# A change to a kernel

A Trainium2 kernel in Tile for eight cores. Each change is traced through the code before it is run; then its result is given, and at the end why.

## The inputs

From the reference program:

~~~python
kernel_name = 'mk_adj_ffn_d2_adj_r2_845830'
~~~

The reference program's inputs, by name, type and shape, before any split over the cores:

~~~text
x: bfloat16 [2048, 256]
adj: bfloat16 [2048, 2048]
L0_gnn_Wgcn1: bfloat16 [256, 256]
L0_gnn_bgcn1: bfloat16 [256]
L0_gnn_Wgcn12: bfloat16 [256, 256]
L0_gnn_bgcn12: bfloat16 [256]
L0_ffn_Wg: bfloat16 [256, 16]
L0_ffn_bg: bfloat16 [16]
L0_ffn_W1: bfloat16 [16, 256, 1024]
L0_ffn_b1: bfloat16 [16, 1024]
L0_ffn_W2: bfloat16 [16, 1024, 256]
L0_ffn_b2: bfloat16 [16, 256]
L0_ffn_gamma: bfloat16 [256]
L0_ffn_beta: bfloat16 [256]
L1_gnn_W: bfloat16 [256, 256]
L1_ffn_Wg: bfloat16 [256, 8]
L1_ffn_W1: bfloat16 [8, 256, 1024]
L1_ffn_b1: bfloat16 [8, 1024]
L1_ffn_W2: bfloat16 [8, 1024, 256]
L1_ffn_b2: bfloat16 [8, 256]
~~~

## The kernel

This version passes the check below.

~~~python
from concourse import bass, mybir
from concourse.masks import make_identity
BF = mybir.dt.bfloat16
F32 = mybir.dt.float32
I32 = mybir.dt.int32
A = mybir.AluOpType
AF = mybir.ActivationFunctionType
ET = mybir.EngineType
G = [list(range(8))]
CORES = ("core_a", "core_b", "hbm")
EPS = 1e-5
LOW, HIGH = -3.0e38, 3.0e38
LAYERS = {
    "L0": (16, 2, [(0, 0, 48), (1, 0, 48), (0, 48, 32), (1, 48, 32)], 80),
    "L1": (8, 1, [(0, 0, 48), (0, 48, 48), (0, 96, 32)], 128),
}
OPTIONAL = {"L0": {2: 0, 3: 1}, "L1": {2: 0}}
def input_shard_spec():
    s2 = (CORES, None)
    return {"x": s2, "adj": s2}
def float_bits(v):
    import struct
    return struct.unpack("<i", struct.pack("<f", v))[0]
def kernel(tc, ins, outs):
    nc = tc.nc
    with (
        tc.sbuf_pool(name="cst", bufs=1) as cst,
        tc.sbuf_pool(name="wk", bufs=2) as wk,
        tc.psum_pool(name="pmm", bufs=7) as pmm,
        tc.psum_pool(name="pwm", bufs=1) as pwm,
        tc.manual_schedule(engines={ET.PE, ET.DVE, ET.Activation, ET.SP}),
    ):
        def mm(shape, dt=F32):
            return pmm.tile(shape, dt, tag="mm", name="mm")
        def sb(shape, dt=F32, name=None):
            return cst.tile(shape, dt, name=name)
        x0 = sb([128, 2, 256], BF, "x0")
        nc.sync.dma_start(out=x0[:], in_=ins["x"].rearrange("(h p) d -> p h d", p=128))
        ad = [sb([128, 2, 512], BF, f"ad{c}") for c in range(4)]
        for c in range(4):
            nc.sync.dma_start(out=ad[c][:], in_=ins["adj"][:, c * 512:(c + 1) * 512].rearrange("(h p) j -> p h j", p=128))
        def wload(name):
            w = sb([128, 2, 256], BF, "w_" + name)
            nc.sync.dma_start(out=w[:], in_=ins[name].rearrange("(k p) d -> p k d", p=128))
            return w
        def bcast(name, n):
            t = sb([128, n], BF, "b_" + name)
            nc.sync.dma_start(out=t[:], in_=ins[name].rearrange("(o n) -> o n", o=1).broadcast_to([128, n]))
            return t
        wg1 = wload("L0_gnn_Wgcn1")
        gb1 = sb([1, 256], BF, "gb1")
        nc.sync.dma_start(out=gb1[:], in_=ins["L0_gnn_bgcn1"].rearrange("(o n) -> o n", o=1))
        wg2 = wload("L0_gnn_Wgcn12")
        gb2 = bcast("L0_gnn_bgcn12", 256)
        wgr = {}
        for L in LAYERS:
            E = LAYERS[L][0]
            wgr[L] = sb([128, 2, E], BF, "wg" + L)
            nc.sync.dma_start(out=wgr[L][:], in_=ins[L + "_ffn_Wg"].rearrange("(k p) e -> p k e", p=128))
        pid = nc.sync.partition_id()
        w1s = {L: sb([128, v[1], 2, 1024], BF, "w1" + L) for L, v in LAYERS.items()}
        w2s = {L: sb([128, v[1], 8, 256], BF, "w2" + L) for L, v in LAYERS.items()}
        def load_w1(L):
            el = LAYERS[L][1]
            for l in range(el):
                nc.sync.dma_start(out=w1s[L][:, l], in_=ins[L + "_ffn_W1"][bass.ds(pid * el + l, 1)].rearrange("e (k p) n -> p (e k) n", p=128))
        def load_w2(L, after):
            el = LAYERS[L][1]
            nc.gpsimd.tensor_copy(w2s[L][0:1, 0, 0, 0:1], after)
            nc.sync.dma_start(out=w2s[L][:], in_=ins[L + "_ffn_W2"][bass.ds(pid * el, el)].rearrange("e (m p) d -> p e m d", p=128))
        load_w1("L0")
        bg = bcast("L0_ffn_bg", 16)
        b1r, b2s = {}, {}
        for L, (E, el, _, _) in LAYERS.items():
            b1r[L] = sb([8 * el, 128], BF, "b1r" + L)
            for l in range(el):
                nc.sync.dma_start(out=b1r[L][8 * l:8 * l + 8, :],
                                  in_=ins[L + "_ffn_b1"][bass.ds(pid * el + l, 1), :].rearrange("e (m p) -> (e m) p", p=128))
            b2s[L] = sb([E, 256], BF, "b2" + L)
            nc.sync.dma_start(out=b2s[L][:], in_=ins[L + "_ffn_b2"][:, :])
        wgl = wload("L1_gnn_W")
        gam = bcast("L0_ffn_gamma", 256)
        bet = bcast("L0_ffn_beta", 256)
        wz = sb([128, 512], BF, "wz")
        nc.vector.memset(wz[:], 1.0)
        ones = wz[:, :128]
        idb = sb([128, 128], BF, "idb")
        make_identity(nc, idb[:])
        mhalf = sb([128, 4], F32, "mhalf")
        nc.vector.memset(mhalf[:], -0.5)
        idf = sb([128, 128], F32, "idf")
        nc.vector.tensor_copy(idf[:], idb[:])
        cmean = sb([128, 128], F32, "cmean")
        nc.vector.memset(cmean[:], 1.0 / 256)
        tri = sb([128, 128], BF, "tri")
        nc.gpsimd.memset(tri[:], 1.0)
        nc.gpsimd.affine_select(out=tri[:], in_=tri[:], compare_op=A.is_ge, fill=0.0, base=0,
                                pattern=[[1, 128]], channel_multiplier=-1)
        lgs = {L: sb([128, 2, v[0] + 6], F32, "lg" + L) for L, v in LAYERS.items()}
        for L in LAYERS:
            nc.vector.memset(lgs[L][:], LOW)
        pw = pwm.tile([128, 512], F32, name="pw")
        def warm(n, cols=512):
            for _ in range(n):
                nc.tensor.matmul(pw[:, :cols], ones, wz[:, :cols], start=True, stop=True)
        def tick(col, n):
            nc.tensor.matmul(pw[0:1, :16], col, idf[:, :16], start=True, stop=True)
            warm(n)
        def rsq(out, in_, n):
            nc.gpsimd.tensor_tensor(out, in_, mhalf[:, :n], A.pow)
        def stats(srcs, epsv, tag):
            st = wk.tile([128, 2, 6], F32, name="st")
            mv = wk.tile([128, 2, 2], F32, name="mv" + tag)
            ve = wk.tile([128, 2], F32, name="ve")
            rs = wk.tile([128, 2], F32, name="rs" + tag)
            for h in range(2):
                nc.vector.bn_stats(st[:, h], srcs[h])
            for h in range(2):
                nc.vector.bn_aggr(mv[:, h], st[:, h])
            if epsv is None:
                nc.vector.tensor_scalar(ve[:], mv[:, :, 1], EPS, None, A.add)
            else:
                nc.vector.tensor_tensor(ve[:], mv[:, :, 1], epsv, A.add)
            rsq(rs[:], ve[:], 2)
            return mv, rs
        def norm(out, src, mv, rs, h):
            nc.vector.tensor_scalar(out, src, mv[:, h, 0:1], rs[:, h:h + 1], A.subtract, A.mult)
        warm(6)
        AT = [sb([128, 2, 256], BF, f"AT{g}") for g in range(8)]
        pd = mm([128, 2])
        def at_group(g, eng):
            pt = mm([128, 2, 256], BF)
            for kk in range(2):
                for h in range(2):
                    o = (g % 2) * 256 + kk * 128
                    nc.tensor.transpose(pt[:, kk, h * 128:(h + 1) * 128], ad[g // 2][:, h, o:o + 128], idb[:])
            if eng == "v":
                nc.vector.tensor_copy(AT[g][:], pt[:])
            else:
                nc.scalar.copy(AT[g][:], pt[:])
        def deg_group(g):
            for h in range(2):
                for kk in range(2):
                    nc.tensor.matmul(pd[:, h:h + 1], AT[g][:, kk, h * 128:(h + 1) * 128], ones[:, 0:1],
                                     start=g == 0 and kk == 0 and h == 0, stop=g == 7 and kk == 1, skip_group_check=True)
        mv, rs = stats([x0[:, 0], x0[:, 1]], None, "a")
        at_group(0, "s")
        at_group(1, "s")
        hx = sb([128, 2, 256], BF, "hx")
        for h in range(2):
            norm(hx[:, h], x0[:, h], mv, rs, h)
        at_group(2, "v")
        at_group(3, "s")
        phx = mm([128, 2, 256], BF)
        for k in range(2):
            for h in range(2):
                nc.tensor.transpose(phx[:, k, h * 128:(h + 1) * 128], hx[:, h, k * 128:(k + 1) * 128], idb[:])
        hxT = sb([128, 2, 256], BF, "hxT")
        nc.vector.tensor_copy(hxT[:], phx[:])
        at_group(4, "v")
        deg_group(0)
        deg_group(1)
        at_group(5, "v")
        deg_group(2)
        deg_group(3)
        at_group(6, "s")
        at_group(7, "v")
        deg_group(4)
        deg_group(5)
        pS = [mm([128, 256]) for h in range(2)]
        for h in range(2):
            for k in range(2):
                nc.tensor.matmul(pS[h][:], hxT[:, k, h * 128:(h + 1) * 128], wg1[:, k], start=k == 0, stop=k == 1)
        deg_group(6)
        deg_group(7)
        degs = sb([128, 2, 2], F32, "degs")
        disb = sb([128, 2, 2], F32, "disb")
        dis, dis1 = disb[:, 0], disb[:, 1]
        nc.vector.tensor_copy(degs[:, 0], pd[:])
        rsq(dis, degs[:, 0], 2)
        nc.vector.tensor_scalar(degs[:, 1], pd[:], 1.0, None, A.add)
        def send_ag(name, parts, sb_out):
            with tc.collective(replica_groups=G, shared_outs=[t[:] for t in sb_out], sems=2) as cc:
                incs = [cc.remote_dma_broadcast_einops(sb_out[h][:], parts[h][:], remote_sem=cc.sems[h],
                                                       repeat="R p d -> S p R d") for h in range(2)]
                for h in range(2):
                    cc.wait_inc(cc.sems[h], incs[h], acquire=[sb_out[h][:]])
        def half_tiles(name, dt=F32):
            return [sb([128, 256], dt, f"{name}{h}") for h in range(2)]
        def ev_tiles(name):
            return [sb([128, 8, 256], BF, f"{name}{h}") for h in range(2)]
        wcs = {}
        for L in LAYERS:
            E = LAYERS[L][0]
            wf = sb([128, 2, E], F32, "wgf" + L)
            nc.scalar.copy(wf[:], wgr[L][:])
            wc = sb([128, 2, E], F32, "wgc" + L)
            pc = mm([128, E])
            for k in range(2):
                nc.tensor.matmul(pc[:], cmean[:], wf[:, k], start=k == 0, stop=k == 1)
            nc.vector.tensor_tensor(wc[:], wf[:], pc[:].unsqueeze(1).broadcast_to([128, 2, E]), A.subtract)
            wcs[L] = wc
        rdeg = sb([128, 2], F32, "rdeg")
        nc.vector.reciprocal(rdeg[:], degs[:, 0])
        s1 = half_tiles("s1", BF)
        nc.vector.tensor_scalar(s1[0][:], pS[0][:], dis[:, 0:1], None, A.mult)
        nc.scalar.activation(s1[1][:], pS[1][:], AF.Copy, scale=dis[:, 1:2])
        ev1 = ev_tiles("ev1")
        send_ag("g1", s1, ev1)
        pwt = mm([128, 2, 256], BF)
        for k in range(2):
            for d in range(2):
                nc.tensor.transpose(pwt[:, d, k * 128:(k + 1) * 128], wg2[:, k, d * 128:(d + 1) * 128], idb[:])
        w12T = sb([128, 2, 256], F32, "w12T")
        nc.scalar.copy(w12T[:], pwt[:])
        warm(2)
        rsq(dis1, degs[:, 1], 2)
        sdeg = sb([128, 2, 2], F32, "sdeg")
        nc.vector.tensor_tensor(sdeg[:, 0], degs[:, 0], dis, A.mult)
        xbs = half_tiles("xbs")
        for h in range(2):
            nc.vector.tensor_tensor(xbs[h][:], x0[:, h], gb2[:], A.add)
            nc.vector.tensor_scalar(xbs[h][:], xbs[h][:], sdeg[:, 0, h:h + 1], None, A.mult)
        pr = mm([1, 256])
        for h in range(2):
            nc.tensor.transpose(pr[:, h * 128:(h + 1) * 128], sdeg[:, 0, h:h + 1], idf[:])
        pwc = mm([128, 2, 16])
        for k in range(2):
            for d in range(2):
                nc.tensor.matmul(pwc[:, k], w12T[:, d, k * 128:(k + 1) * 128], wcs["L0"][:, d], start=d == 0, stop=d == 1)
        sdh = sb([1, 256], BF, "sdh")
        sdl = sb([1, 256], BF, "sdl")
        nc.vector.tensor_copy(sdh[:], pr[:])
        nc.vector.tensor_tensor(sdl[:], pr[:], sdh[:], A.subtract)
        def rows_T(rows):
            pt = [mm([128, 2, 128]) for h in range(2)]
            rT = [wk.tile([128, 2, 128], F32, name=f"rT{h}", bufs=1) for h in range(2)]
            for h in range(2):
                for k in range(2):
                    nc.tensor.transpose(pt[h][:, k], rows[h][:, k * 128:(k + 1) * 128], idf[:])
                nc.scalar.copy(rT[h][:], pt[h][:])
            return rT
        def rows_gate(L, pl, rT):
            for h in range(2):
                for k in range(2):
                    nc.tensor.matmul(pl[:, h], rT[h][:, k], wcs[L][:, k], start=h == 0 and k == 0, stop=False, skip_group_check=True)
        rT = rows_T(xbs)
        wch = sb([128, 2, 16], BF, "wch")
        wcl = sb([128, 2, 16], BF, "wcl")
        nc.vector.tensor_copy(wch[:], pwc[:])
        nc.vector.tensor_tensor(wcl[:], pwc[:], wch[:], A.subtract)
        epd = sb([128, 2, 2], F32, "epd")
        nc.vector.tensor_scalar(epd[:], degs[:], EPS, None, A.mult)
        nc.vector.tensor_tensor(sdeg[:, 1], degs[:, 1], dis1, A.mult)
        pz1 = [mm([128, 256]) for h in range(2)]
        for p in range(2):
            for r in range(8):
                for h in range(2):
                    nc.tensor.matmul(pz1[h][:], AT[r][:, p, h * 128:(h + 1) * 128], ev1[p][:, r],
                                     start=p == 0 and r == 0, stop=p == 1 and r == 7, skip_group_check=True)
            if p == 0:
                for h in range(2):
                    hs = slice(h * 128, (h + 1) * 128)
                    for sd in (sdh, sdl):
                        nc.tensor.matmul(pz1[h][:], sd[:, hs], gb1[:], start=False, stop=False, skip_group_check=True)
        h1 = half_tiles("h1", BF)
        nc.scalar.activation(h1[0][:], pz1[0][:], AF.Relu, scale=rdeg[:, 0:1])
        nc.vector.tensor_scalar(h1[1][:], pz1[1][:], rdeg[:, 1:2], 0.0, A.mult, A.max)
        load_w2("L0", ev1[1][0:1, 0, 0:1])
        ev2 = ev_tiles("ev2")
        send_ag("g2", h1, ev2)
        pz = [mm([128, 256]) for h in range(2)]
        pl = mm([128, 2, 16])
        rows_gate("L0", pl, rT)
        for h in range(2):
            nc.tensor.matmul(pz[h][:], idf[:], xbs[h][:], start=True, stop=False, skip_group_check=True)
        b1s = {}
        for L, (E, el, _, _) in LAYERS.items():
            pt = mm([128, 8 * el], BF)
            nc.tensor.transpose(pt[:], b1r[L][:], idb[:8 * el, :8 * el])
            b1s[L] = sb([128, 8 * el], F32, "b1" + L)
            nc.scalar.copy(b1s[L][:], pt[:])
        iot = {}
        starts = {}
        for v in LAYERS.values():
            for _, c0, cw in v[2]:
                starts[c0] = max(cw, starts.get(c0, 0))
        for c0, cw in starts.items():
            t = sb([128, cw, 8], BF, f"iota{c0}")
            nc.vector.memset(t[0:1, 0, 0:1], 0.0)
            nc.gpsimd.iota(t[:], pattern=[[1, cw], [0, 8]], base=1 + c0, channel_multiplier=0,
                           allow_small_or_imprecise_dtypes=True)
            iot[c0] = t
        slotg = sb([128, 8], F32, "slotg")
        nc.vector.memset(slotg[0:1, 0:1], 0.0)
        nc.gpsimd.iota(slotg[:], pattern=[[16, 8]], base=1, channel_multiplier=1, allow_small_or_imprecise_dtypes=True)
        blk = sb([128, 8], F32, "blk")
        nc.vector.memset(blk[:], -16.0)
        nc.gpsimd.affine_select(out=blk[:], in_=blk[:], compare_op=A.is_ge, fill=0.0, base=-16, pattern=[[-16, 8]],
                                channel_multiplier=1)
        sel = {}
        for L, (E, el, _, _) in LAYERS.items():
            for l in range(el):
                sp = sb([E, 8, 16], BF, f"sp{L}{l}")
                nc.scalar.copy(sp[:], idb[:E, l * 8:l * 8 + 8].unsqueeze(2).broadcast_to([E, 8, 16]))
                sg = sb([E, 8, 16], BF, f"sg{L}{l}")
                nc.scalar.copy(sg[:], idb[:E, :E].rearrange("p (r l) -> p l r", l=el)[:, l].unsqueeze(2).broadcast_to([E, 8, 16]))
                sel[L, l] = sp, sg
        def agg_T(ev, own, hook, fill):
            pa = [mm([128, 256]) for d in range(2)]
            warm(fill)
            aT = [wk.tile([128, 256], BF, name=f"aT{d}") for d in range(2)]
            for p in range(2):
                for dh in range(2):
                    for r in range(8):
                        nc.tensor.matmul(pa[dh][:], ev[p][:, r, dh * 128:(dh + 1) * 128], AT[r][:, p],
                                         start=p == 0 and r == 0, stop=p == 1 and r == 7, skip_group_check=True)
                if p == 0 and own is not None:
                    for dh in range(2):
                        for h in range(2):
                            nc.tensor.matmul(pa[dh][:, h * 128:(h + 1) * 128], own[h][:, dh * 128:(dh + 1) * 128], idb[:],
                                             start=False, stop=False, skip_group_check=True)
                    hook()
            nc.scalar.copy(aT[0][:], pa[0][:])
            nc.vector.tensor_copy(aT[1][:], pa[1][:])
            return aT
        def select(L, hook):
            E, el, units, cap = LAYERS[L]
            lg = lgs[L]
            m8 = wk.tile([128, 2, 8], F32, name="m8")
            mr = wk.tile([128, 2, E + 6], F32, name="mr" + L)
            mask = wk.tile([128, 2, E], BF, name="mask" + L)
            for h in range(2):
                nc.vector.max(m8[:, h], lg[:, h, :E])
            nc.vector.memset(m8[:, :, 2:8], LOW)
            for h in range(2):
                nc.vector.match_replace(mr[:, h], m8[:, h], lg[:, h], HIGH)
            nc.vector.tensor_tensor(mask[:], mr[:, :, :E], lg[:, :, :E], A.not_equal)
            hook(m8)
            pp = mm([128, 2, E])
            nc.tensor.matmul(pp[:, 0], tri[:], mask[:, 0], start=True, stop=True)
            nc.tensor.matmul(pp[:, 1], ones, mask[:, 0], start=True, stop=False)
            nc.tensor.matmul(pp[:, 1], tri[:], mask[:, 1], start=False, stop=True)
            pos = wk.tile([128, 2, el, 8], BF, name="pos" + L)
            nc.vector.tensor_tensor(pos[:], pp[:].rearrange("p h (d l) -> p h l d", l=el),
                                    mask[:].rearrange("p h (d l) -> p h l d", l=el), A.mult)
            return m8, mask, pos, pp
        def dispatch(L, pos, pp, f, mid):
            E, el, units, cap = LAYERS[L]
            nu = len(units)
            Ps, Xr, Xs = [], [], []
            for i, (l, c0, cw) in enumerate(units):
                Ps.append(wk.tile([128, 2, cw, 8], BF, name=f"P{i}", tag=f"P{i}", bufs=1))
                Xs.append(wk.tile([128, 8, 2 * cw + 2], BF, name=f"Xs{i}", tag=f"Xs{i}", bufs=1))
                Xr.append(sb([128, 8, 2 * cw + 2], BF, f"Xr{L}{i}"))
            with tc.collective(replica_groups=G, shared_outs=[t[:] for t in Xr], sems=nu) as cc:
                incs = []
                for i, (l, c0, cw) in enumerate(units):
                    for h in range(2):
                        nc.vector.tensor_tensor(Ps[i][:, h], iot[c0][:, :cw], pos[:, h, l].unsqueeze(1).broadcast_to([128, cw, 8]), A.is_equal)
                    nc.vector.tensor_copy(Xs[i][:, :, 2 * cw:], pp[:, 1].rearrange("p (d l) -> p l d", l=el)[:, l].unsqueeze(2).broadcast_to([128, 8, 2]))
                for i, (l, c0, cw) in enumerate(units):
                    if i == 2:
                        mid()
                    for k in range(2):
                        pxs = mm([128, cw, 8])
                        for h in range(2):
                            nc.tensor.matmul(pxs[:].rearrange("p c d -> p (c d)"), f[h][:, k * 128:(k + 1) * 128],
                                             Ps[i][:, h].rearrange("p c d -> p (c d)"), start=h == 0, stop=h == 1)
                        src = pxs[:].rearrange("p c d -> p d c")
                        dst = Xs[i][:, :, k * cw:(k + 1) * cw]
                        if i > 0 and k == 1:
                            nc.vector.tensor_copy(dst, src)
                        else:
                            nc.scalar.copy(dst, src)
                    incs.append(cc.remote_dma_broadcast_einops(Xr[i][:], Xs[i][:], remote_sem=cc.sems[i], rearrange="R p S f -> S p R f"))
                    if i > 0:
                        cc.wait_inc(cc.sems[i - 1], incs[i - 1], acquire=[Xr[i - 1][:]])
                cc.wait_inc(cc.sems[nu - 1], incs[nu - 1], acquire=[Xr[nu - 1][:]])
            pT = rows16_T(L, [pos[:, h].rearrange("p l d -> p (l d)") for h in range(2)], "pT")
            bp = mm([128, el, 256])
            for l in range(el):
                nc.tensor.matmul(bp[:, l], sel[L, l][0][:].rearrange("p r a -> p (r a)"), pT[:], start=True, stop=True)
            return bp, Xr
        def gate_exp(L, m8, nm, rs):
            E, el, units, cap = LAYERS[L]
            ex = wk.tile([128, 2, E], F32, name="ex" + L)
            sm = wk.tile([128, 2], F32, name="sm")
            for h in range(2):
                nc.scalar.activation(ex[:, h], lgs[L][:, h, :E], AF.Exp, bias=nm[:, h:h + 1],
                                     scale=1.0 if rs is None else rs[:, h:h + 1], accum_out=sm[:, h:h + 1])
            return ex, sm
        def gates(L, mask, ex, sm):
            E, el, units, cap = LAYERS[L]
            gt = wk.tile([128, 2, E], F32, name="gt" + L)
            rsm = wk.tile([128, 2], F32, name="rsm")
            nc.vector.reciprocal(rsm[:], sm[:])
            for h in range(2):
                nc.vector.scalar_tensor_tensor(gt[:, h], ex[:, h], rsm[:, h:h + 1], mask[:, h], A.mult, A.mult)
            gtb = wk.tile([128, 2, E], BF, name="gtb" + L)
            if L == "L1":
                tv = wk.tile([128, 2], F32, name="tv")
                nc.vector.reduce_sum(tv[:], gt[:], axis=mybir.AxisListType.X)
                nc.vector.tensor_scalar(tv[:], tv[:], 1e-6, None, A.add)
                nc.vector.reciprocal(tv[:], tv[:])
                for h in range(2):
                    nc.vector.tensor_scalar(gtb[:, h], gt[:, h], tv[:, h:h + 1], None, A.mult)
            else:
                nc.vector.tensor_copy(gtb[:], gt[:])
            return gtb
        def rows16_T(L, halves, name):
            E = LAYERS[L][0]
            pgt = mm([E, 256], BF)
            for h in range(2):
                nc.tensor.transpose(pgt[:, h * 128:(h + 1) * 128], halves[h], idb[:])
            gT = wk.tile([E, 256], BF, name=name + L)
            nc.scalar.copy(gT[:], pgt[:])
            return gT
        def gated_selection(L, bp, gtb):
            E, el, units, cap = LAYERS[L]
            copy = nc.scalar.copy if L == "L0" else nc.vector.tensor_copy
            ps = wk.tile([128, el, 256], BF, name="ps" + L, bufs=1)
            gs = wk.tile([128, el, 256], BF, name="gs" + L, bufs=1)
            made = []
            def first():
                copy(ps[:], bp[:])
                made.append(rows16_T(L, [gtb[:, h] for h in range(2)], "gT"))
            def second():
                bg = mm([128, el, 256])
                for l in range(el):
                    nc.tensor.matmul(bg[:, l], sel[L, l][1][:].rearrange("p r a -> p (r a)"), made[0][:], start=True, stop=True)
                copy(gs[:], bg[:])
            GTs, parts = [], []
            for i, (l, c0, cw) in enumerate(units):
                nq = cw // 16
                GT = wk.tile([128, nq, 256], BF, name=f"GT{i}", tag=f"GT{i}", bufs=1)
                for q in range(nq):
                    def part(l=l, q=q, g=c0 // 16 + q, GT=GT):
                        nc.vector.scalar_tensor_tensor(GT[:, q], ps[:, l], slotg[:, g:g + 1], gs[:, l], A.is_equal, A.mult)
                    parts.append(part)
                GTs.append(GT)
            return GTs, parts, first, second, made
        def overflow(L, cnt, pos, gtb, f, res, act):
            E, el, units, cap = LAYERS[L]
            n = nc.values_load(cnt[127:128, 0:1].bitcast(I32), min_val=0, max_val=float_bits(512.0))
            with tc.If(n > float_bits(cap + 0.5)):
                with tc.sbuf_pool(name="ov" + L, bufs=1) as ov:
                    over = ov.tile([128, 2, E], F32, name="over", bufs=1)
                    for h in range(2):
                        nc.vector.scalar_tensor_tensor(over[:, h].rearrange("p (d l) -> p l d", l=el), pos[:, h], cap + 0.5,
                                                       gtb[:, h].rearrange("p (d l) -> p l d", l=el), A.is_gt, A.mult)
                    fT = ov.tile([128, 2, 256], BF, name="fT", bufs=1)
                    pwb = pw[:].bitcast(BF)
                    for k in range(2):
                        for h in range(2):
                            o = k * 256 + h * 128
                            nc.tensor.transpose(pwb[:, o:o + 128], f[h][:, k * 128:(k + 1) * 128], idb[:])
                    nc.vector.tensor_copy(fT[:].rearrange("p k t -> p (k t)"), pwb[:, :512])
                    br = ov.tile([8 * E, 128], BF, name="br", bufs=1)
                    nc.sync.dma_start(out=br[:], in_=ins[L + "_ffn_b1"].rearrange("e (m p) -> (e m) p", p=128))
                    nc.tensor.transpose(pwb[:, :8 * E], br[:], idb[:8 * E, :8 * E])
                    ba = ov.tile([128, 8 * E], F32, name="ba", bufs=1)
                    nc.vector.tensor_copy(ba[:], pwb[:, :8 * E])
                    with tc.For_i(0, E, 1) as e:
                        we1 = ov.tile([128, 2, 1024], BF, name="we1")
                        we2 = ov.tile([128, 8, 256], BF, name="we2")
                        nc.sync.dma_start(out=we1[:], in_=ins[L + "_ffn_W1"][bass.ds(e, 1)].rearrange("o (k p) n -> p (o k) n", p=128))
                        nc.sync.dma_start(out=we2[:], in_=ins[L + "_ffn_W2"][bass.ds(e, 1)].rearrange("o (m p) d -> p (o m) d", p=128))
                        ht = ov.tile([128, 8, 256], BF, name="hto")
                        be = ov.tile([128, 8], F32, name="be")
                        oe = ov.tile([128, 2], F32, name="oe")
                        nc.vector.tensor_copy(be[:], ba[:, bass.ds(e * 8, 8)])
                        nc.vector.tensor_copy(oe[:].unsqueeze(2), over[:, :, bass.ds(e, 1)])
                        for m in range(8):
                            for k in range(2):
                                nc.tensor.matmul(pw[:, :256], we1[:, k, m * 128:(m + 1) * 128], fT[:, k], start=k == 0, stop=k == 1)
                            nc.scalar.activation(ht[:, m], pw[:, :256], act, bias=be[:, m:m + 1])
                        for h in range(2):
                            for m in range(8):
                                nc.tensor.matmul(pw[:, :256], ht[:, m, h * 128:(h + 1) * 128], we2[:, m], start=m == 0, stop=m == 7)
                            nc.vector.scalar_tensor_tensor(res[h][:], pw[:, :256], oe[:, h:h + 1], res[h][:], A.mult, A.add)
        def experts(L, Xr, bp, gtb, hi, res, act):
            E, el, units, cap = LAYERS[L]
            w1, w2, b1, b2 = w1s[L], w2s[L], b1s[L], b2s[L]
            GTs, parts, prep1, prep2, made = gated_selection(L, bp, gtb)
            optional = OPTIONAL[L]
            first, last = 0, 1
            nqs = [cw // 16 for _, _, cw in units]
            hts = [wk.tile([128, 8, nq, 8, 16], BF, name=f"ht{i}", tag=f"ht{i}", bufs=1) for i, nq in enumerate(nqs)]
            pieces = [(i, 0, nqs[i]) for i in (first, *optional)] + [(last, 0, 2), (last, 2, 3)]
            Yr = [sb([128, q1 - q0, 256], BF, f"Yr{L}{j}") for j, (i, q0, q1) in enumerate(pieces)]
            Ys = [wk.tile([128, q1 - q0, 256], BF, name=f"Ys{j}", tag=f"Ys{j}", bufs=1) for j, (i, q0, q1) in enumerate(pieces)]
            count = [0]
            rel = [wk.tile([128, 256], BF, name=f"rel{h}", bufs=1) for h in range(2)]
            reh = hi or [wk.tile([128, 256], BF, name=f"reh{h}", bufs=1) for h in range(2)]
            for h in range(2):
                if hi is None:
                    nc.gpsimd.tensor_copy(reh[h][:], res[h][:])
                nc.gpsimd.tensor_tensor(rel[h][:], res[h][:], reh[h][:], A.subtract)
            for j, (i, q0, q1) in enumerate(pieces):
                if i in optional:
                    nc.gpsimd.memset(Ys[j][:], 0.0)
            def ffn1(i, m, q0=0, q1=None):
                l, c0, cw = units[i]
                q1 = nqs[i] if q1 is None else q1
                bb = b1[:, l * 8 + m:l * 8 + m + 1]
                ps = mm([128, q1 - q0, 8, 16])
                for k in range(2):
                    rhs = Xr[i][:, :, k * cw + q0 * 16:k * cw + q1 * 16].rearrange("p s (q a) -> p q s a", a=16)
                    nc.tensor.matmul(ps[:], w1[:, l, k, m * 128:(m + 1) * 128], rhs, start=k == 0, stop=k == 1)
                dst = hts[i][:, m, q0:q1]
                if act == AF.Relu and (m in (2, 5, 7) or i in optional and m % 2):
                    nc.vector.tensor_scalar(dst, ps[:], bb, 0.0, A.add, A.max)
                else:
                    nc.scalar.activation(dst, ps[:], act, bias=bb)
                    if i == last and len(parts) > 4:
                        parts.pop(0)()
            def ffn2(j, q):
                i, q0, q1 = pieces[j]
                l = units[i][0]
                py = mm([128, 256])
                for m in range(8):
                    nc.tensor.matmul(py[:], hts[i][:, m, q].rearrange("p s a -> p (s a)"), w2[:, l, m], start=m == 0, stop=m == 7)
                if count[0] % 2 == 0 or act == AF.Gelu and i == first:
                    nc.vector.tensor_copy(Ys[j][:, q - q0], py[:])
                else:
                    nc.scalar.copy(Ys[j][:, q - q0], py[:])
                count[0] += 1
                if i not in optional and parts and len(parts) <= 4:
                    parts.pop(0)()
            for m in range(8):
                ffn1(first, m)
                if m == 2:
                    prep1()
                if m == 5:
                    prep2()
            most = {}
            for i, j in optional.items():
                cw = units[j][2]
                t = wk.tile([128, 1], F32, name=f"most{i}")
                nc.vector.reduce_max(t[:], Xr[j][:, :, 2 * cw], axis=mybir.AxisListType.X)
                most[i] = t
            for m in range(8):
                ffn1(last, m)
                if act == AF.Gelu and m in (2, 4, 6):
                    ffn2(0, m // 2 - 1)
            for i in optional:
                n = nc.values_load(most[i][127:128, 0:1].bitcast(I32), engines=(ET.PE, ET.DVE, ET.Activation),
                                   min_val=0, max_val=float_bits(512.0))
                (j,) = [j for j in range(len(pieces)) if pieces[j][0] == i]
                def rows16(q):
                    if q == nqs[i]:
                        return
                    with tc.If(n > float_bits(units[i][1] + 16 * q + 0.5)):
                        for m in range(8):
                            ffn1(i, m, q, q + 1)
                        ffn2(j, q)
                        rows16(q + 1)
                rows16(0)
            with tc.collective(replica_groups=G, shared_outs=[t[:] for t in Yr], sems=len(pieces)) as cc:
                incs = {}
                def send(j):
                    incs[j] = cc.remote_dma_broadcast_einops(Yr[j][:], Ys[j][:], remote_sem=cc.sems[j],
                                                             rearrange="R (S a) q d -> S (R a) q d")
                for j in range(1, len(pieces) - 2):
                    send(j)
                if act == AF.Relu:
                    for q in range(3):
                        ffn2(0, q)
                send(0)
                def combine(j):
                    i, q0, q1 = pieces[j]
                    cc.wait_inc(cc.sems[j], incs[j], acquire=[Yr[j][:]])
                    for h in range(2):
                        for q in range(q0, q1):
                            nc.tensor.matmul(po[h][:], GTs[i][:, q, h * 128:(h + 1) * 128], Yr[j][:, q - q0], start=False,
                                             stop=j == len(pieces) - 1 and q == q1 - 1, skip_group_check=True)
                for j in range(len(pieces) - 2, len(pieces)):
                    for q in range(*pieces[j][1:]):
                        ffn2(j, q)
                    send(j)
                while parts:
                    parts.pop(0)()
                po = [mm([128, 256]) for h in range(2)]
                gT = made[0]
                for h in range(2):
                    nc.tensor.matmul(po[h][:], idb[:], reh[h][:], start=True, stop=False, skip_group_check=True)
                    nc.tensor.matmul(po[h][:], idb[:], rel[h][:], start=False, stop=False, skip_group_check=True)
                    nc.tensor.matmul(po[h][:], gT[:, h * 128:(h + 1) * 128], b2[:], start=False, stop=False, skip_group_check=True)
                for j in range(1, len(pieces) - 2):
                    combine(j)
                combine(0)
                combine(len(pieces) - 2)
                combine(len(pieces) - 1)
            return po
        off = sb([128, 1], F32, "off")
        nc.vector.reduce_sum(off[:], blk[:], axis=mybir.AxisListType.X)
        nc.vector.tensor_scalar(slotg[:], slotg[:], off[:], None, A.add)
        aT = agg_T(ev2, None, None, 2)
        for dh in range(2):
            for h in range(2):
                nc.tensor.matmul(pz[h][:], aT[dh][:, h * 128:(h + 1) * 128], wg2[:, dh], start=False, stop=dh == 1,
                                 skip_group_check=True)
        for dh in range(2):
            for h in range(2):
                for w in (wch, wcl):
                    nc.tensor.matmul(pl[:, h], aT[dh][:, h * 128:(h + 1) * 128], w[:, dh], start=False,
                                     stop=dh == 1 and w is wcl, skip_group_check=True)
        warm(6)
        mv, rs = stats([pz[0][:], pz[1][:]], epd[:, 0], "b")
        tick(rs[:, 0:1], 3)
        for h in range(2):
            nc.vector.scalar_tensor_tensor(lgs["L0"][:, h, :16], pl[:, h], rs[:, h:h + 1], bg[:], A.mult, A.add)
        nmr = wk.tile([128, 2], F32, name="nmr")
        f0b = half_tiles("f0b", BF)
        nm = wk.tile([128, 2], F32, name="nm")
        def hook(m8):
            nc.vector.scalar_tensor_tensor(nmr[:], mv[:, :, 0], -1.0, rs[:], A.mult, A.mult)
            nc.vector.tensor_scalar(nm[:], m8[:, :, 0], -1.0, None, A.mult)
        m8, mask, pos, pp = select("L0", hook)
        for h in range(2):
            nc.scalar.activation(f0b[h][:], pz[h][:], AF.Identity, scale=rs[:, h:h + 1], bias=nmr[:, h:h + 1])
        ex, sm = gate_exp("L0", m8, nm, None)
        warm(4)
        cnt = wk.tile([128, 1], F32, name="cnt")
        f0 = half_tiles("f0")
        got = []
        def mid():
            nc.vector.reduce_max(cnt[:], pp[:, 1], axis=mybir.AxisListType.X)
            got.append(gates("L0", mask, ex, sm))
        bp, Xr = dispatch("L0", pos, pp, f0b, mid)
        gtb = got[0]
        for h in range(2):
            nc.scalar.activation(f0[h][:], pz[h][:], AF.Identity, scale=rs[:, h:h + 1], bias=nmr[:, h:h + 1])
        nc.gpsimd.tensor_copy(w1s["L1"][0:1, 0, 0, 0:1], Xr[3][0:1, 0, 0:1])
        load_w1("L1")
        load_w2("L1", Xr[3][0:1, 0, 0:1])
        warm(3)
        overflow("L0", cnt, pos, gtb, f0b, f0, AF.Relu)
        x1b = half_tiles("x1b")
        for h in range(2):
            nc.vector.scalar_tensor_tensor(x1b[h][:], pz[h][:], dis[:, h:h + 1], bet[:], A.mult, A.add)
        po = experts("L0", Xr, bp, gtb, f0b, f0, AF.Relu)
        mvc = wk.tile([128, 2, 2], F32, name="mvc")
        rsc = wk.tile([128, 2], F32, name="rsc")
        vec = wk.tile([128, 2], F32, name="vec")
        st = wk.tile([128, 2, 6], F32, name="st")
        x2 = half_tiles("x2")
        x2t = half_tiles("x2t")
        h2 = half_tiles("h2", BF)
        def half_stats(src, mvx, vex, rsx, h):
            nc.vector.bn_stats(st[:, h], src)
            nc.vector.bn_aggr(mvx[:, h], st[:, h])
            nc.vector.tensor_scalar(vex[:, h:h + 1], mvx[:, h, 1:2], EPS, None, A.add)
            rsq(rsx[:, h:h + 1], vex[:, h:h + 1], 1)
        warm(5)
        for h in range(2):
            half_stats(po[h][:], mvc, vec, rsc, h)
        tick(vec[:, 1:2], 5)
        for h in range(2):
            nc.vector.scalar_tensor_tensor(x2t[h][:], po[h][:], mvc[:, h, 0:1], gam[:], A.subtract, A.mult)
        mvd = wk.tile([128, 2, 2], F32, name="mvd")
        sc = wk.tile([128, 2], F32, name="sc")
        ved = wk.tile([128, 2], F32, name="ved")
        nb = wk.tile([128, 1], F32, name="nb")
        st = wk.tile([128, 2, 6], F32, name="st")
        def x2_half(h):
            nc.vector.scalar_tensor_tensor(x2[h][:], x2t[h][:], rsc[:, h:h + 1], x1b[h][:], A.mult, A.add)
        def x2_stats(h):
            nc.vector.bn_stats(st[:, h], x2[h][:])
            nc.vector.bn_aggr(mvd[:, h], st[:, h])
            nc.vector.tensor_scalar(ved[:, h:h + 1], mvd[:, h, 1:2], EPS, degs[:, 1, h:h + 1], A.add, A.mult)
            rsq(sc[:, h:h + 1], ved[:, h:h + 1], 1)
            tick(ved[:, h:h + 1], 4)
        x2_half(0)
        x2_stats(0)
        x2_half(1)
        nc.vector.scalar_tensor_tensor(nb[:], mvd[:, 0, 0:1], -1.0, sc[:, 0:1], A.mult, A.mult)
        nc.scalar.activation(h2[0][:], x2[0][:], AF.Identity, scale=sc[:, 0:1], bias=nb[:])
        x2_stats(1)
        norm(h2[1][:], x2[1][:], mvd, sc, 1)
        ev3 = ev_tiles("ev3")
        send_ag("g3", h2, ev3)
        x2s = half_tiles("x2s")
        for h in range(2):
            nc.vector.tensor_scalar(x2s[h][:], x2[h][:], sdeg[:, 1, h:h + 1], None, A.mult)
        pl = mm([128, 2, 8])
        rT = rows_T(x2s)
        aT = agg_T(ev3, h2, lambda: rows_gate("L1", pl, rT), 0)
        pzT = [mm([128, 256]) for j in range(2)]
        pz = [mm([128, 256]) for h in range(2)]
        for dh in range(2):
            for j in range(2):
                nc.tensor.matmul(pzT[j][:], wgl[:, dh, j * 128:(j + 1) * 128], aT[dh][:], start=dh == 0, stop=dh == 1)
        for dh in range(2):
            for h in range(2):
                nc.tensor.matmul(pz[h][:], aT[dh][:, h * 128:(h + 1) * 128], wgl[:, dh], start=dh == 0, stop=dh == 1)
        rT = [wk.tile([128, 256], F32, name=f"rTz{j}", bufs=1) for j in range(2)]
        nc.scalar.activation(rT[0][:], pzT[0][:], AF.Relu)
        nc.scalar.activation(rT[1][:], pzT[1][:], AF.Relu)
        for j in range(2):
            for h in range(2):
                nc.tensor.matmul(pl[:, h], rT[j][:, h * 128:(h + 1) * 128], wcs["L1"][:, j], start=False, stop=j == 1,
                                 skip_group_check=True)
        warm(4)
        u3 = half_tiles("u3")
        for h in range(2):
            nc.vector.scalar_tensor_tensor(u3[h][:], pz[h][:], 0.0, x2s[h][:], A.max, A.add)
        mv, rs = stats([u3[0][:], u3[1][:]], epd[:, 1], "e")
        nc.vector.tensor_copy(lgs["L1"][:, :, :8], pl[:])
        f1b = half_tiles("f1b", BF)
        nmr = wk.tile([128, 2], F32, name="nmr")
        nm = wk.tile([128, 2], F32, name="nm")
        def hook(m8):
            nc.vector.scalar_tensor_tensor(nmr[:], mv[:, :, 0], -1.0, rs[:], A.mult, A.mult)
            nc.vector.scalar_tensor_tensor(nm[:], m8[:, :, 0], -1.0, rs[:], A.mult, A.mult)
        m8, mask, pos, pp = select("L1", hook)
        for h in range(2):
            nc.scalar.activation(f1b[h][:], u3[h][:], AF.Identity, scale=rs[:, h:h + 1], bias=nmr[:, h:h + 1])
        ex, sm = gate_exp("L1", m8, nm, rs)
        warm(2)
        cnt = wk.tile([128, 1], F32, name="cnt")
        x3 = half_tiles("x3")
        got = []
        def mid():
            nc.vector.reduce_max(cnt[:], pp[:, 1], axis=mybir.AxisListType.X)
            got.append(gates("L1", mask, ex, sm))
        bp, Xr = dispatch("L1", pos, pp, f1b, mid)
        gtb = got[0]
        for h in range(2):
            nc.scalar.activation(x3[h][:], u3[h][:], AF.Copy, scale=dis1[:, h:h + 1])
        dm = wk.tile([128, 1], F32, name="dm")
        nc.scalar.activation(dm[:], sm[:, 0:1], AF.Gelu)
        warm(8)
        overflow("L1", cnt, pos, gtb, f1b, x3, AF.Gelu)
        po = experts("L1", Xr, bp, gtb, None, x3, AF.Gelu)
        x4 = half_tiles("x4", BF)
        nc.vector.tensor_copy(x4[0][:], po[0][:])
        nc.scalar.copy(x4[1][:], po[1][:])
        fin = ev_tiles("fin")
        send_ag("fin", x4, fin)
        for h in range(2):
            nc.sync.dma_start(out=outs[0].rearrange("(r h p) d -> h p r d", p=128, h=2)[h], in_=fin[h][:])
~~~

## The check

Each version is built for the chip and then run in the instruction-level simulator with its race detector on. The run must end, and the outputs must be finite and agree with the reference within bounds. A version can fail by a data race, a semaphore race, a deadlock, NaN or inf, wrong values, a read of memory that it has not written, or a refusal by the build. The simulator fills memory that was never written with NaN and refuses most reads of bytes that still belong to an earlier tile. Tile gives a tile its slot at its first write; tiles of one tag take their slots in the order in which the code first writes them, while other ready work may be reordered; a deadlock over slots is found when the kernel is built.

## Change 1, to the kernel above

~~~diff
--- before.py
+++ after.py
@@ -479,7 +479,7 @@
                             for m in range(8):
                                 nc.tensor.matmul(pw[:, :256], ht[:, m, h * 128:(h + 1) * 128], we2[:, m], start=m == 0, stop=m == 7)
                             nc.vector.scalar_tensor_tensor(res[h][:], pw[:, :256], oe[:, h:h + 1], res[h][:], A.mult, A.add)
-        def experts(L, Xr, bp, gtb, hi, res, act):
+        def experts(L, Xr, bp, gtb, reh, rel, act):
             E, el, units, cap = LAYERS[L]
             w1, w2, b1, b2 = w1s[L], w2s[L], b1s[L], b2s[L]
             GTs, parts, prep1, prep2, made = gated_selection(L, bp, gtb)
@@ -491,12 +491,6 @@
             Yr = [sb([128, q1 - q0, 256], BF, f"Yr{L}{j}") for j, (i, q0, q1) in enumerate(pieces)]
             Ys = [wk.tile([128, q1 - q0, 256], BF, name=f"Ys{j}", tag=f"Ys{j}", bufs=1) for j, (i, q0, q1) in enumerate(pieces)]
             count = [0]
-            rel = [wk.tile([128, 256], BF, name=f"rel{h}", bufs=1) for h in range(2)]
-            reh = hi or [wk.tile([128, 256], BF, name=f"reh{h}", bufs=1) for h in range(2)]
-            for h in range(2):
-                if hi is None:
-                    nc.gpsimd.tensor_copy(reh[h][:], res[h][:])
-                nc.gpsimd.tensor_tensor(rel[h][:], res[h][:], reh[h][:], A.subtract)
             for j, (i, q0, q1) in enumerate(pieces):
                 if i in optional:
                     nc.gpsimd.memset(Ys[j][:], 0.0)
@@ -513,7 +507,7 @@
                     nc.vector.tensor_scalar(dst, ps[:], bb, 0.0, A.add, A.max)
                 else:
                     nc.scalar.activation(dst, ps[:], act, bias=bb)
-                    if i == last and len(parts) > 4:
+                    if i == last and m in (0, 1, 3):
                         parts.pop(0)()
             def ffn2(j, q):
                 i, q0, q1 = pieces[j]
@@ -526,7 +520,7 @@
                 else:
                     nc.scalar.copy(Ys[j][:, q - q0], py[:])
                 count[0] += 1
-                if i not in optional and parts and len(parts) <= 4:
+                if i not in optional and parts and act == AF.Relu:
                     parts.pop(0)()
             for m in range(8):
                 ffn1(first, m)
@@ -544,6 +538,12 @@
                 ffn1(last, m)
                 if act == AF.Gelu and m in (2, 4, 6):
                     ffn2(0, m // 2 - 1)
+            po = [mm([128, 256]) for h in range(2)]
+            gT = made[0]
+            for h in range(2):
+                nc.tensor.matmul(po[h][:], idb[:], reh[h][:], start=True, stop=False, skip_group_check=True)
+                nc.tensor.matmul(po[h][:], idb[:], rel[h][:], start=False, stop=False, skip_group_check=True)
+                nc.tensor.matmul(po[h][:], gT[:, h * 128:(h + 1) * 128], b2[:], start=False, stop=False, skip_group_check=True)
             for i in optional:
                 n = nc.values_load(most[i][127:128, 0:1].bitcast(I32), engines=(ET.PE, ET.DVE, ET.Activation),
                                    min_val=0, max_val=float_bits(512.0))
@@ -581,12 +581,6 @@
                     send(j)
                 while parts:
                     parts.pop(0)()
-                po = [mm([128, 256]) for h in range(2)]
-                gT = made[0]
-                for h in range(2):
-                    nc.tensor.matmul(po[h][:], idb[:], reh[h][:], start=True, stop=False, skip_group_check=True)
-                    nc.tensor.matmul(po[h][:], idb[:], rel[h][:], start=False, stop=False, skip_group_check=True)
-                    nc.tensor.matmul(po[h][:], gT[:, h * 128:(h + 1) * 128], b2[:], start=False, stop=False, skip_group_check=True)
                 for j in range(1, len(pieces) - 2):
                     combine(j)
                 combine(0)
@@ -623,7 +617,7 @@
         ex, sm = gate_exp("L0", m8, nm, None)
         warm(4)
         cnt = wk.tile([128, 1], F32, name="cnt")
-        f0 = half_tiles("f0")
+        f0r = half_tiles("f0r", BF)
         got = []
         def mid():
             nc.vector.reduce_max(cnt[:], pp[:, 1], axis=mybir.AxisListType.X)
@@ -631,16 +625,16 @@
         bp, Xr = dispatch("L0", pos, pp, f0b, mid)
         gtb = got[0]
         for h in range(2):
-            nc.scalar.activation(f0[h][:], pz[h][:], AF.Identity, scale=rs[:, h:h + 1], bias=nmr[:, h:h + 1])
+            nc.vector.scalar_tensor_tensor(f0r[h][:], pz[h][:], rs[:, h:h + 1], f0b[h][:], A.mult, A.subtract)
         nc.gpsimd.tensor_copy(w1s["L1"][0:1, 0, 0, 0:1], Xr[3][0:1, 0, 0:1])
         load_w1("L1")
         load_w2("L1", Xr[3][0:1, 0, 0:1])
         warm(3)
-        overflow("L0", cnt, pos, gtb, f0b, f0, AF.Relu)
+        overflow("L0", cnt, pos, gtb, f0b, f0r, AF.Relu)
         x1b = half_tiles("x1b")
         for h in range(2):
             nc.vector.scalar_tensor_tensor(x1b[h][:], pz[h][:], dis[:, h:h + 1], bet[:], A.mult, A.add)
-        po = experts("L0", Xr, bp, gtb, f0b, f0, AF.Relu)
+        po = experts("L0", Xr, bp, gtb, f0b, f0r, AF.Relu)
         mvc = wk.tile([128, 2, 2], F32, name="mvc")
         rsc = wk.tile([128, 2], F32, name="rsc")
         vec = wk.tile([128, 2], F32, name="vec")
@@ -733,7 +727,12 @@
         nc.scalar.activation(dm[:], sm[:, 0:1], AF.Gelu)
         warm(8)
         overflow("L1", cnt, pos, gtb, f1b, x3, AF.Gelu)
-        po = experts("L1", Xr, bp, gtb, None, x3, AF.Gelu)
+        reh = half_tiles("reh", BF)
+        rel = half_tiles("rel", BF)
+        for h in range(2):
+            nc.gpsimd.tensor_copy(reh[h][:], x3[h][:])
+            nc.gpsimd.tensor_tensor(rel[h][:], x3[h][:], reh[h][:], A.subtract)
+        po = experts("L1", Xr, bp, gtb, reh, rel, AF.Gelu)
         x4 = half_tiles("x4", BF)
         nc.vector.tensor_copy(x4[0][:], po[0][:])
         nc.scalar.copy(x4[1][:], po[1][:])
~~~

### Trace

1. Hunks in order.
 - `experts` takes `reh, rel` in place of `hi, res`.
 - The block that made `rel`/`reh` in `wk` on gpsimd goes.
 - `ffn1` pops a GT part on `m in (0, 1, 3)` instead of `len(parts) > 4`.
 - `ffn2` pops when `act == AF.Relu`.
 - `po` (two tiles of PSUM tag `mm`) and its six opening matmuls move ahead of the optional `tc.If` blocks.
 - L0: F32 `f0` becomes BF `f0r`, written by VectorE as `pz*rs - f0b`, and is passed to `overflow` and `experts`.
 - L1: `reh`, `rel` become `cst` tiles, filled on gpsimd after `overflow`.

2. Names. Does the body of `experts` still read `hi` or `res`? The only readers were the removed lines; the matmuls use `reh[h]` and `rel[h]`, now parameters. `f0` was read by `overflow` and `experts` only, and both calls now pass `f0r`. In L0 `reh` is `f0b`, written by the `AF.Identity` activations before `dispatch`. In L1 `reh` is written by `tensor_copy`, then `rel` by the subtract, before the call. Every byte has a writer first.

3. Space. Per partition `f0` held 2 x 1024 B and `f0r` holds 2 x 512 B. The `wk` tiles `rel0/1`, `reh0/1` were 4 x 512 B with `bufs=1`; the new `cst` ones are 4 x 512 B. The net change is 1024 B less.

4. Operands of the new VectorE line, `scalar_tensor_tensor(f0r[h][:], pz[h][:], rs[:, h:h + 1], f0b[h][:], A.mult, A.subtract)`. It has one PSUM tensor, one SBUF tensor, an F32 [128,1] pointer scalar and a BF16 output in SBUF. The Trainium skill's PSUM page allows a VectorE instruction one tensor input from PSUM, and that is met. All operands start at partition 0. `f0b` is written on ScalarE, which also reads `pz`; VectorE reads later in code, and Tile orders both the tile dependency and same-bank accesses of two engines. The next reader of `pz`, the `x1b` line, is on VectorE too. No unordered pair appears.

5. Values of `f0r`. Before, `f0 = pz*rs + nmr`, with `nmr = -mean*rs`, so `reh + rel` was the normalized row. Now `f0b + f0r = pz*rs`, so `nmr` is missing. Is this a wrong value? It adds `mean*rs` to each row of `po`, the same number in all 256 columns. The readers of L0's `po` are `half_stats(po[h][:], mvc, vec, rsc, h)` and `x2t = (po - mvc mean) * gam`. The variance does not change under a row constant, and `mvc[:, h, 0:1]` includes the constant and removes it. Then `x2 = x2t*rsc + x1b`, and `x1b` comes from `pz` directly. The omission cancels exactly in algebra.

6. Rounding of `f0r`. The old low part was about the BF16 error of `f0b` (around 2^-9 of an O(1) value), itself rounded to BF16, leaving about 1e-5. The new low part also carries `mean*rs`. The mean over 256 features of a mixed row may be about a tenth of the deviation, which rounds with an error up to about 2e-4. Can this tip L1's routing? The logits also take `agg_T(ev3, h2, ...)`, where `h2` is BF16 with errors near 2e-3 per element, and `po` takes BF16 `GT` and `Ys`. The new error is no larger than what is carried already, unless row means are large against the deviation. The input draw is not printed, so a small risk remains.

7. Overflow on `f0r`. `res[h] = pw*oe + res[h]` now rounds to BF16 after each expert, up to 16 times, when `n > float_bits(80.5)`. With 256 tokens choosing 2 of 16, the mean count is 32, so the branch is unlikely under ordinary routing. If taken, most additions are of zero (`oe` = 0) and repeat rounding of an unchanged value is exact. The sum is still correct, as the constant survives.

8. Order of L1 split against `overflow`. `overflow("L1", ..., x3, ...)` changes F32 `x3` in place; `tensor_copy(reh, x3)` comes after in code and Tile orders it. The gpsimd subtract reads `reh` written by the previous gpsimd op. The GPSIMD page warns of different cores' partitions; here each core reads its own partitions, and Tile orders this pair too.

9. Parts. L0 has 3+3+2+2 = 10 parts. In `ffn1(last, m)`, Relu sends m = 2, 5, 7 to VectorE, while m = 0, 1, 3 take the ScalarE branch: 3 pops, 7 left. `ffn2(0, 0..2)` pops 3, leaving 4; the pieces (1,0,2) and (1,2,3) pop 3, leaving 1; `while parts` pops that. L1 has 3+3+2 = 8: 3 pops leave 5, Gelu `ffn2` pops none, and `while` pops 5. No pop from an empty list. `ps` and `gs` are filled by `prep1` (m == 2) and `prep2` (m == 5) of the first loop, before any part. All GTs are written before the first `combine`, which follows the `while`. Optional `ffn2` pops nothing, so no GT write falls inside a `tc.If`.

10. PSUM slots. `po` now holds 2 of 7 `mm` slots through the optional blocks and all later `ffn2`. Could a later tile need a slot that `po` holds, in rotation? In L0 `pz` stays live across eight `pxs` tiles, `pp`, `pgt` and `bp`, more than seven first writes, so slots come from a free pool. At `po`'s first write, `bp` was released by `copy(ps[:], bp[:])`, `bg` by `copy(gs[:], bg[:])`, `pz` by `x1b` (L0) or `u3` (L1). What remains are `ffn1`/`ffn2` tiles whose evacuations precede in code. Then five slots serve tiles that each live for one evacuation, nested `rows16` included. None of those evacuations waits on `po`. No cycle.

11. Accumulation across the Ifs. Each `po[h]` is [128,256] F32, 1 KiB padded to a bank of its own. By the PSUM page, `start=True` clears bits over one bank, so `ffn1`/`ffn2` starts in other banks leave `po`'s bits set. The bits persist, and `combine` adds with `start=False`. The opening start is unconditional, so a skipped If does not matter.

12. Waits of the moved block. `gT = made[0]` is filled by `prep1` at m == 2 of the first loop, ahead of the new position. `b2s` was loaded at the start. PE now needs `rel` sooner: in L0 it comes from VectorE before `overflow`; in L1 from gpsimd, whose inputs are `x3` and `reh` alone. Neither depends on later PE work, so there is no loop. The semaphore waits in `combine` and `send` keep their order.

13. Weighing. The riskiest new access is `f0r`, lacking `nmr`; it is closed by `scalar_tensor_tensor(x2t[h][:], po[h][:], mvc[:, h, 0:1], gam[:], A.subtract, A.mult)`. The second, `po` held across the Ifs, closes on the free slots. What is left is rounding, so wrong values would be the likeliest failure. The forecast is a pass.

Verdict before the run: it passes the check (chance of passing: 85 in 100).

### Result

The version deadlocked.

~~~text
concourse.bass_interp.DeadlockException: Deadlock detected!
Tile Ys1_1580 (needed by I-1583, InstMemset from kernel.py::496) is waiting for a slot of tag 'Ys1' (without tag= or offset=, a tile's tag is its name) of pool 'wk' (bufs=1); all of that tag's slots are held by Ys1_792.
Tile mm_900 (needed by I-899, BassTileConditionalBlock from kernel.py::554) is waiting for a slot of tag 'mm' (without tag= or offset=, a tile's tag is its name) of pool 'pmm' (bufs=7); only 2 of that tag's slots are held (by mm_879, mm_880), but this control-flow block can't start until as many are free as its body uses.
If the tiles on a line above must be live at the same time, raise bufs= for their tag or give some of them another tag.
Core 0, ins I-986, InstTensorLoad from kernel.py::548 deadlocked waiting for instruction I-899, BassTileConditionalBlock from kernel.py::554 to start in instruction I-986
Core 0, ins I-987, InstTensorLoad from kernel.py::548 deadlocked waiting for instruction I-899, BassTileConditionalBlock from kernel.py::554 to start in instruction I-987
Core 0, ins I-991, InstRegisterAlu from kernel.py::548 deadlocked waiting for instruction I-987, InstTensorLoad from kernel.py::548 to start in instruction I-991
Core 0, ins I-993, InstRegisterAlu from kernel.py::548 deadlocked waiting for instruction I-991, InstRegisterAlu from kernel.py::548 to start in instruction I-993
Core 0, ins I-996, InstSeqAssert from kernel.py::548 deadlocked
~~~

## Trying a fix

The `mm` line of the message names the conditional block at line 554, the outer `tc.If` of `rows16`. It cannot start until `pmm` has as many free slots as its body uses; `mm_879` and `mm_880` hold two. These are likely the two `po` tiles, which change 1 first writes ahead of the optional blocks and `combine` adds to after them. One `rows16` level writes eight `ffn1` tiles and one `ffn2` tile, so L0's two nested levels write 18, more than all seven slots, while only five are free. Step 10 counted one slot per evacuation and missed this reservation. The `Ys1` wait and the `values_load` lines likely follow from it. The repair chosen opens `po` after the blocks. Splitting the pool would shrink `mm` for the whole kernel, so the placement is mended instead, still ahead of the collective.

~~~diff
--- before.py
+++ after.py
@@ -539,10 +539,4 @@
                 if act == AF.Gelu and m in (2, 4, 6):
                     ffn2(0, m // 2 - 1)
-            po = [mm([128, 256]) for h in range(2)]
-            gT = made[0]
-            for h in range(2):
-                nc.tensor.matmul(po[h][:], idb[:], reh[h][:], start=True, stop=False, skip_group_check=True)
-                nc.tensor.matmul(po[h][:], idb[:], rel[h][:], start=False, stop=False, skip_group_check=True)
-                nc.tensor.matmul(po[h][:], gT[:, h * 128:(h + 1) * 128], b2[:], start=False, stop=False, skip_group_check=True)
             for i in optional:
                 n = nc.values_load(most[i][127:128, 0:1].bitcast(I32), engines=(ET.PE, ET.DVE, ET.Activation),
@@ -558,4 +552,10 @@
                         rows16(q + 1)
                 rows16(0)
+            po = [mm([128, 256]) for h in range(2)]
+            gT = made[0]
+            for h in range(2):
+                nc.tensor.matmul(po[h][:], idb[:], reh[h][:], start=True, stop=False, skip_group_check=True)
+                nc.tensor.matmul(po[h][:], idb[:], rel[h][:], start=False, stop=False, skip_group_check=True)
+                nc.tensor.matmul(po[h][:], gT[:, h * 128:(h + 1) * 128], b2[:], start=False, stop=False, skip_group_check=True)
             with tc.collective(replica_groups=G, shared_outs=[t[:] for t in Yr], sems=len(pieces)) as cc:
                 incs = {}
~~~

Both layers now reach every optional block with no `po` tile held, as in the passing kernel. Afterwards `po` takes two slots and five serve the remaining `ffn2` tiles, each evacuated before `combine`. The collective is no obstacle: `dispatch` already holds both `pz` tiles across one. SBUF use is unchanged by the patch. What remains is a value fault hidden by the deadlock, from the BF16 `f0r` without `nmr`; its row constant cancels and its rounding is small. Chance of passing: 90 in 100.

The patched version passed the check.

The run confirms that holding `po` across the optional blocks was the fault and shows no second one; the patched version was not run on a chip. The patch cures it. It gives up the start of the six opening matmuls ahead of those blocks, keeping them ahead of the collective. Both layers share the mended lines. How many slots a block demands stays unprinted, and the pass does not isolate the rounding of `f0r`.

## Why change 1 failed

The deciding rule is the message's own: this control-flow block can't start until as many `mm` slots are free as its body uses, so a tile held across it is taken from what it may claim. `po` is released only after `combine` and the reads that follow `experts`, all behind the block, which closes the circle. In the original, `po` was first written after the Ifs, and that order protected them.

On a chip. The build stops while the instructions are being ordered, so no program exists and nothing reaches a chip.

The trace in hindsight. Step 10 visited the right place and closed it wrongly: "Then five slots serve tiles that each live for one evacuation, nested `rows16` included." It treated the body of a `tc.If` like straight-line code, where slots recycle one by one. A conditional is scheduled as a discrete unit, and nothing checked what it must have free before it starts.

The claim "No cycle" looked only at whether evacuations wait on `po`, not at whether the block itself waits for `po`'s slots. The loops in `rows16` gave the tile count, and `po` was newly live across exactly that block.

Step 13 repeats the error in "`po` held across the Ifs, closes on the free slots" and ranks rounding above it. Step 6's size for the row mean is a guess, but the patched version keeps `f0r` and passes. The pop counts of step 9 and the byte sum of step 3 recount correctly.

To carry over. When a change makes a pool tile live across a `tc.If`, count the same-tag tiles its body writes first, nested blocks included. The block starts only when the slots used by the tiles first written in it are free at once: here a body of 18 tiles ran where seven slots could be free and was refused with five, so a body that first writes more tiles than `bufs` may need every slot.
